# A change to a kernel

A Trainium2 kernel in Tile for eight cores. Each change is traced through the code before it is run; then its result is given, and at the end why.

## The inputs

From the reference program:

~~~python
kernel_name = 'mk_sandwich_d1_jaxref_r4_2120cc'
_drawn_inputs = setup_float32
def setup_float32(seed: int=0):
    np.random.seed(seed)
    _w = jnp.asarray
    def _L0_attn_setup():
        import jax, jax.numpy as jnp
        import numpy as np
        DIM = 512
        HIDDEN = 1024
        BATCH = 4
        SEQ = 512
        key = jax.random.key(0)
        ks = jax.random.split(key, 4)
        scale_in = 1.0 / np.sqrt(DIM)
        scale_out = 1.0 / np.sqrt(HIDDEN)
        return {'x': jax.random.normal(ks[0], (BATCH, SEQ, DIM), dtype=jnp.float32), 'W_in': jax.random.normal(ks[1], (HIDDEN, DIM), dtype=jnp.float32) * scale_in, 'b_in': jnp.zeros((HIDDEN,), dtype=jnp.float32), 'W_out': jax.random.normal(ks[2], (DIM, HIDDEN), dtype=jnp.float32) * scale_out, 'b_out': jnp.zeros((DIM,), dtype=jnp.float32), 'gamma': jnp.ones((HIDDEN,), dtype=jnp.float32), 'beta': jnp.zeros((HIDDEN,), dtype=jnp.float32)}
    _L0_attn_in = _L0_attn_setup()
    def _L0_ffn_setup():
        import jax, jax.numpy as jnp
        import numpy as np
        B, S, H, I = (1, 64, 512, 1536)
        def _quantized_matmul(x, w, scale):
            wq = w.astype(jnp.float8_e4m3fn).astype(x.dtype)
            y = jnp.einsum('bsi,io->bso', x, wq)
            return y * scale
        key = jax.random.key(0)
        ks = jax.random.split(key, 7)
        return {'x': jax.random.normal(ks[0], (B, S, H), dtype=jnp.float32), 'gate_w': jax.random.normal(ks[1], (H, I), dtype=jnp.float32) * 0.02, 'up_w': jax.random.normal(ks[2], (H, I), dtype=jnp.float32) * 0.02, 'down_w': jax.random.normal(ks[3], (I, H), dtype=jnp.float32) * 0.02, 'gate_scale': jax.random.uniform(ks[4], (I,), dtype=jnp.float32, minval=0.5, maxval=1.5), 'up_scale': jax.random.uniform(ks[5], (I,), dtype=jnp.float32, minval=0.5, maxval=1.5), 'down_scale': jax.random.uniform(ks[6], (H,), dtype=jnp.float32, minval=0.5, maxval=1.5)}
    _L0_ffn_in = _L0_ffn_setup()
    _d = {'L0_attn_x': _L0_attn_in['x'], 'L0_attn_W_in': _L0_attn_in['W_in'], 'L0_attn_b_in': _L0_attn_in['b_in'], 'L0_attn_W_out': _L0_attn_in['W_out'], 'L0_attn_b_out': _L0_attn_in['b_out'], 'L0_attn_gamma': _L0_attn_in['gamma'], 'L0_attn_beta': _L0_attn_in['beta'], 'L0_ffn_gate_w': _L0_ffn_in['gate_w'], 'L0_ffn_up_w': _L0_ffn_in['up_w'], 'L0_ffn_down_w': _L0_ffn_in['down_w'], 'L0_ffn_gate_scale': _L0_ffn_in['gate_scale'], 'L0_ffn_up_scale': _L0_ffn_in['up_scale'], 'L0_ffn_down_scale': _L0_ffn_in['down_scale']}
    _x0 = _d['L0_attn_x']
    _d['L0_attn_x'] = jax.random.normal(jax.random.fold_in(jax.random.key(0), 1), (2, 1024, 512), dtype=_x0.dtype)
    del _x0
    return _d
def setup_float32(seed=0):
    import zlib
    import numpy as np
    out = dict(_drawn_inputs(seed))
    spreads = {'L0_attn_b_in': (0.0, 0.1),
     'L0_attn_b_out': (0.0, 0.1),
     'L0_attn_gamma': (1.0, 0.2),
     'L0_attn_beta': (0.0, 0.1)}
    factors = {}
    for name, (base, spread) in spreads.items():
        noise = np.random.default_rng([zlib.crc32(name.encode()), seed]).standard_normal(out[name].shape)
        drawn = base * np.exp(spread * noise) if base else spread * noise
        out[name] = jnp.asarray(drawn.astype(out[name].dtype))
    for name, factor in factors.items():
        out[name] = (out[name] * factor).astype(out[name].dtype)
    return out
def setup_inputs():
    return {k: jnp.asarray(v).astype(jnp.bfloat16) for k, v in setup_float32(0).items()}
~~~

## The kernel

This version passes the check below.

~~~python
import numpy as np
import concourse.bass as bass
from concourse import mybir
from concourse.kernels.custom_comms.operand import get_peer_info
from concourse.libnrt import PhysicalAddress, logical_to_physical_core_id
from concourse.masks import make_identity
BF = mybir.dt.bfloat16
F32 = mybir.dt.float32
I32 = mybir.dt.int32
U16 = mybir.dt.uint16
ACT = mybir.ActivationFunctionType
OP = mybir.AluOpType
L = 8
H = L // 2
WARM = 64
TOK = 256
MEET = 5
HALO = WARM + L
HC = HALO // L
T = HALO + TOK
C = TOK // L
CC = C + 1
TC = HC + C
NS = 4
EPS = 1e-5
NQ = 1536
WORDER = (("d", 0), ("g", 0), ("g", 1), ("d", 1), ("g", 2), ("g", 3), ("d", 2), ("u", 0), ("u", 1), ("d", 3), ("u", 2), ("u", 3))
def input_shard_spec():
    return {}
def kernel(tc, ins, outs):
    nc = tc.nc
    x, out = ins["L0_attn_x"], outs[0]
    xf = x[:, :, :].rearrange("b s d -> (b s) d")
    w_in, w_out = ins["L0_attn_W_in"], ins["L0_attn_W_out"]
    pid_sp = nc.sync.partition_id()
    mask_np = np.ones((8, 128), np.float32)
    mask_np[0] = 0.0
    mask_np[4] = 0.0
    mask_dram = nc.inline_tensor(mask_np)
    with tc.tile_pool(name="const", bufs=1) as cp, tc.tile_pool(name="work", bufs=2) as wp, \
            tc.tile_pool(name="psz", bufs=6, space=bass.MemoryType.PSUM) as ppz, \
            tc.tile_pool(name="psb", bufs=2, space=bass.MemoryType.PSUM) as ppb, \
            tc.manual_schedule():
        def psz(shape, dt, nm):
            return ppz.tile(shape, dt, name=nm, tag="z")
        def psb(shape, dt, nm):
            return ppb.tile(shape, dt, name=nm, tag="b")
        win = [cp.tile([128, 2, 512], BF, name=f"win{i}") for i in range(4)]
        w_in_v = w_in[:, :].rearrange("(g p) d -> p g d", p=128)
        xt = [cp.tile([128, 512], BF, name=f"xt{i}") for i in range(2)]
        xh = cp.tile([HALO, 512], BF, name="xh")
        def half_rows(v, h):
            return v.rearrange("(c h e) d -> h c e d", h=2, e=H)[h]
        for i in range(2):
            nc.scalar.dma_start(out=win[i][:], in_=w_in_v[:, 2 * i:2 * i + 2, :])
        nc.sync.dma_start(out=xt[0][:], in_=half_rows(xf[bass.ds(pid_sp * TOK, TOK), :], 0))
        nc.sync.dma_start(out=xt[1][:], in_=half_rows(xf[bass.ds(pid_sp * TOK, TOK), :], 1))
        hoff = (pid_sp * TOK + (2048 - HALO)) % 2048
        nc.sync.dma_start(out=xh[:], in_=xf[bass.ds(hoff, HALO), :])
        for i in range(2, 4):
            nc.sync.dma_start(out=win[i][:], in_=w_in_v[:, 2 * i:2 * i + 2, :])
        mask = cp.tile([128, 1], F32, name="mask")
        nc.sync.dma_start(out=mask[:], in_=mask_dram[bass.ds(pid_sp, 1), :].rearrange("o p -> p o"))
        wout = cp.tile([128, 4, 1024], BF, name="wout")
        for i in range(2):
            nc.sync.dma_start(out=wout[:, 2 * i:2 * i + 2, :],
                              in_=w_out[256 * i:256 * i + 256, :].rearrange("(k p) h -> p k h", p=128))
        bout = cp.tile([1, 512], BF, name="bout")
        nc.sync.dma_start(out=bout[:], in_=ins["L0_attn_b_out"][:].rearrange("(o d) -> o d", o=1))
        gw = ins["L0_ffn_gate_w"][:, :].rearrange("(k p) i -> p k i", p=128)
        uw = ins["L0_ffn_up_w"][:, :].rearrange("(k p) i -> p k i", p=128)
        dw = ins["L0_ffn_down_w"][:, :].rearrange("(k p) h -> p k h", p=128)
        raw = {}
        dsc = cp.tile([128, 512], BF, name="dsc")
        for nm, k in WORDER:
            t = cp.tile([128, NQ], BF, name=f"raw{nm}{k}")
            if nm == "d":
                nc.sync.dma_start(out=t[:].rearrange("p (a h) -> p a h", a=3), in_=dw[:, 3 * k:3 * k + 3, :])
            else:
                nc.sync.dma_start(out=t[:], in_=(gw if nm == "g" else uw)[:, k, :])
            raw[nm, k] = t
        nc.sync.dma_start(out=dsc[:], in_=ins["L0_ffn_down_scale"][:].rearrange("(o d) -> o d", o=1).broadcast_to([128, 512]))
        ident = cp.tile([128, 128], BF, name="ident")
        make_identity(nc, ident[:])
        vec = cp.tile([48, 128], BF, name="vec")
        for nm, r0, n in (("L0_attn_gamma", 0, 8), ("L0_attn_b_in", 8, 8), ("L0_attn_beta", 16, 8),
                          ("L0_ffn_gate_scale", 24, 12), ("L0_ffn_up_scale", 36, 12)):
            nc.gpsimd.dma_start(out=vec[r0:r0 + n, :], in_=ins[nm][:].rearrange("(g p) -> g p", p=128))
        zero = cp.tile([128, 512], BF, name="zero")
        nc.vector.memset(zero[:], 0.0)
        stall = cp.tile([128, 9, 9], F32, name="stall")
        nc.vector.memset(stall[:], 0.0)
        nc.vector.memset(stall[:, :, 8:9], 512 * EPS)
        mvall = cp.tile([128, 9, 2], F32, name="mvall")
        rsall = cp.tile([128, 9], F32, name="rsall")
        mhalf = cp.tile([128, 1], F32, name="mhalf")
        nc.vector.memset(mhalf[:], -0.5)
        ones = cp.tile([1, 128], BF, name="ones")
        nc.vector.memset(ones[:], 1.0)
        onef = cp.tile([128, 1], F32, name="onef")
        nc.vector.memset(onef[:], 1.0)
        init = cp.tile([128, 2, CC], BF, name="init")
        nc.gpsimd.memset(init[:], 0.0)
        def spin(n, cols=512):
            wu = psz([128, 512], F32, "wu")
            for _ in range(n):
                nc.tensor.matmul(wu[:, :cols], lhsT=zero[:, :128], rhs=zero[:, :cols], start=True, stop=True)
        def stats(src, parts, n):
            nc.vector.bn_stats(out=stall[:parts, n, 0:6], in_=src)
            nc.vector.bn_aggr(out=mvall[:parts, n, :], in_=stall[:parts, n, :])
            nc.gpsimd.tensor_tensor(out=rsall[:parts, n:n + 1], in0=mvall[:parts, n, 1:2], in1=mhalf[:parts, :], op=OP.pow)
        def center(out, src, parts, n):
            nc.vector.tensor_scalar(out=out, in0=src, scalar1=mvall[:parts, n, 0:1], scalar2=rsall[:parts, n:n + 1],
                                    op0=OP.subtract, op1=OP.mult)
        winT = cp.tile([128, 8, 4, 128], BF, name="winT")
        def win_t(g, eng, ps=psb):
            pt = ps([128, 4, 128], BF, "pt")
            for k in range(4):
                nc.tensor.transpose(pt[:, k, :], win[g // 2][:, g % 2, k * 128:(k + 1) * 128], ident[:])
            (nc.vector.tensor_copy if eng is nc.vector else nc.scalar.copy)(winT[:, g, :, :], pt[:])
        xT = cp.tile([128, 4, T], BF, name="xT")
        xTm = xT[:, :, HALO:].rearrange("p k (c h e) -> p k h c e", h=2, e=H)
        def x_t(n, eng, ps=psb):
            parts = srcs[n][1]
            pt = ps([128, 4, 128], BF, "ptx")
            for k in range(4):
                nc.tensor.transpose(pt[:, k, :parts], xns[n][:parts, k * 128:(k + 1) * 128], ident[:parts, :parts])
            copy = nc.vector.tensor_copy if eng is nc.vector else nc.scalar.copy
            if n < 2:
                copy(xTm[:, :, n, :, :], pt[:].rearrange("p k (c e) -> p k c e", e=H))
            else:
                copy(xT[:, :, :HALO], pt[:, :, :HALO])
        srcs = ((xt[0], 128), (xt[1], 128), (xh, HALO))
        xns = [wp.tile([128, 512], BF, name=f"xn{n}") for n in range(3)]
        def bn(n):
            src, parts = srcs[n]
            nc.vector.bn_stats(out=stall[:parts, n, 0:6], in_=src[:, :])
        def agg(n):
            parts = srcs[n][1]
            nc.vector.bn_aggr(out=mvall[:parts, n, :], in_=stall[:parts, n, :])
            nc.gpsimd.tensor_tensor(out=rsall[:parts, n:n + 1], in0=mvall[:parts, n, 1:2], in1=mhalf[:parts, :], op=OP.pow)
        def norm(n):
            src, parts = srcs[n]
            center(xns[n][:parts, :], src[:, :], parts, n)
        spin(5)
        win_t(0, nc.scalar)
        win_t(1, nc.scalar)
        win_t(2, nc.scalar)
        win_t(3, nc.scalar)
        bn(0)
        agg(0)
        bn(2)
        agg(2)
        norm(0)
        bn(1)
        agg(1)
        norm(2)
        norm(1)
        spin(4)
        pv = psb([128, 48], BF, "pv")
        nc.tensor.transpose(pv[:], vec[:], ident[:48, :48])
        vT = cp.tile([128, 48], F32, name="vT")
        nc.vector.tensor_copy(vT[:], pv[:])
        x_t(0, nc.scalar)
        win_t(4, nc.scalar, psz)
        win_t(5, nc.scalar, psz)
        bias = cp.tile([128, 8], F32, name="bias")
        nc.vector.tensor_add(bias[:], vT[:, 8:16], vT[:, 16:24])
        for j in range(2):
            nc.gpsimd.tensor_scalar(out=init[:, j, 0:1], in0=mask[:], scalar1=-1.0, scalar2=1.0, op0=OP.mult, op1=OP.mult)
            nc.gpsimd.tensor_copy(init[:, j, 1:2], mask[:])
        diag = [cp.tile([128, 2, 128], BF, name=f"diag{i}") for i in range(NS)]
        for g in range(8):
            nc.gpsimd.tensor_scalar(out=diag[g // 2][:, g % 2, :], in0=ident[:], scalar1=vT[:, g:g + 1],
                                    scalar2=1.0, op0=OP.mult, op1=OP.mult)
        U = [cp.tile([128, 2, T], BF, name=f"U{i}") for i in range(NS)]
        Uv = [u[:].rearrange("p g (c e) -> p g c e", e=L) for u in U]
        pus = {}
        def u_mm(gs, n):
            for g in gs:
                if g not in pus:
                    pus[g] = psz([128, T], F32, "pu")
                pu, u = pus[g], U[g // 2]
                out = pu[:, HALO:].rearrange("p (c h e) -> p h c e", h=2, e=H)[:, n] if n < 2 else pu[:, :HALO]
                rhs = (lambda k: xTm[:, k, n, :, :]) if n < 2 else (lambda k: xT[:, k, :HALO])
                for k in range(4):
                    nc.tensor.matmul(out, lhsT=winT[:, g, k, :], rhs=rhs(k), start=(k == 0), stop=(k == 3), skip_group_check=True)
                if n == 2:
                    nc.vector.tensor_scalar(out=u[:, g % 2, :HALO], in0=pu[:, :HALO], scalar1=bias[:, g:g + 1], scalar2=mask[:, 0:1],
                                            op0=OP.add, op1=OP.mult)
                elif n == 1:
                    if g % 2:
                        nc.vector.tensor_scalar(out=u[:, g % 2, HALO:], in0=pu[:, HALO:], scalar1=bias[:, g:g + 1], scalar2=None, op0=OP.add)
                    else:
                        nc.scalar.activation(u[:, g % 2, HALO:], pu[:, HALO:], ACT.Identity, bias=bias[:, g:g + 1])
        u_mm((0, 1), 0)
        x_t(2, nc.vector)
        u_mm((2, 3), 0)
        x_t(1, nc.vector)
        u_mm(range(4), 2)
        win_t(6, nc.scalar)
        win_t(7, nc.scalar)
        u_mm(range(4), 1)
        u_mm(range(4, 8), 2)
        u_mm(range(4, 8), 0)
        u_mm(range(4, 8), 1)
        xc = [cp.tile([128, 512], F32, name=f"xc{h}") for h in range(2)]
        vx1 = cp.tile([128, 2], F32, name="vx1")
        nc.gpsimd.tensor_scalar(out=vx1[:], in0=mvall[:, 0:2, 1], scalar1=1.0, scalar2=1.0, op0=OP.add, op1=OP.mult)
        for h in range(2):
            nc.gpsimd.tensor_scalar(out=xc[h][:], in0=xt[h][:], scalar1=mvall[:, h, 0:1], scalar2=2.0 / 512, op0=OP.subtract, op1=OP.mult)
        woT = cp.tile([128, 8, 512], BF, name="woT")
        wot = {}
        def wout_t(g, half):
            if half == 0:
                wot[g] = psb([128, 4, 128], BF, "pto")
            for k in range(2 * half, 2 * half + 2):
                nc.tensor.transpose(wot[g][:, k, :], wout[:, k, g * 128:(g + 1) * 128], ident[:])
            if half:
                nc.vector.tensor_copy(woT[:, g, :], wot[g][:].rearrange("p a b -> p (a b)"))
        def quant(nm, k):
            r = raw[nm, k]
            tag = "d" if nm == "d" else "w"
            m = wp.tile([128, NQ], BF, name="qm" + tag)
            tt = wp.tile([128, NQ], BF, name="qt" + tag)
            yield lambda: nc.vector.tensor_scalar(out=m[:].bitcast(U16), in0=r[:].bitcast(U16), scalar1=0x7F80, scalar2=None, op0=OP.bitwise_and)
            yield lambda: nc.vector.tensor_scalar(out=m[:], in0=m[:], scalar1=2.0 ** -6, scalar2=24.0, op0=OP.max, op1=OP.mult)
            if nm == "d":
                nc.gpsimd.tensor_add(tt[:], r[:], m[:])
                nc.gpsimd.tensor_sub(r[:], tt[:], m[:])
            else:
                yield lambda: nc.vector.tensor_add(tt[:], r[:], m[:])
                yield lambda: nc.vector.tensor_sub(r[:], tt[:], m[:])
        def scale_down(k):
            v = raw["d", k][:].rearrange("p (a h) -> p a h", a=3)
            nc.vector.tensor_tensor(out=v, in0=v, in1=dsc[:].unsqueeze(1).broadcast_to([128, 3, 512]), op=OP.mult)
        def dve_work():
            todo = [quant(nm, k) for nm, k in WORDER]
            active = []
            while todo or active:
                if todo and len(active) < 2:
                    active.append(todo.pop(0))
                q = active.pop(0)
                op = next(q, None)
                if op:
                    yield op
                    active.append(q)
            for k in range(4):
                yield lambda k=k: scale_down(k)
        st0 = [cp.tile([128, 2, CC], BF, name=f"st{i}") for i in range(NS)]
        S = [[cp.tile([128, 2, CC, H], BF, name=f"S{h}_{i}") for i in range(NS)] for h in range(2)]
        AHEAD = 2
        def run(steps, after=None):
            zs = {}
            def prefill(n):
                if n < len(steps):
                    i, c0, cols, e, _, _ = steps[n]
                    zs[n] = psz([128, 2, CC], F32, "z")
                    nc.tensor.matmul(zs[n][:, :, :cols], lhsT=ident[:], rhs=Uv[i][:, :, c0:c0 + cols, e], start=True, stop=False,
                                     skip_group_check=True)
            for n in range(AHEAD):
                prefill(n)
            for n, (i, c0, cols, e, src, dst) in enumerate(steps):
                z = zs.pop(n)
                for j in range(2):
                    nc.tensor.matmul(z[:, j, :cols], lhsT=diag[i][:, j, :], rhs=src(j), start=False, stop=True, skip_group_check=True)
                nc.scalar.activation(dst, z[:, :, :cols], ACT.Tanh)
                prefill(n + AHEAD)
                if after:
                    after(n)
        def main_pass(lo, first):
            steps = []
            for t in range(L):
                h, e = divmod(t, H)
                for i in range(NS):
                    if e:
                        src = (lambda j, i=i, h=h, e=e: S[h][i][:, j, lo:, e - 1])
                    elif h:
                        src = (lambda j, i=i: S[0][i][:, j, lo:, H - 1])
                    else:
                        src = (lambda j, i=i: first(i, j))
                    steps.append((i, WARM // L + lo, CC - lo, t, src, S[h][i][:, :, lo:, e]))
            return steps
        pys = [None, None]
        def y_part(h, g):
            if g < 0:
                nc.tensor.matmul(pys[h][:], lhsT=ones[:], rhs=bout[:], start=True, stop=False)
            else:
                nc.tensor.matmul(pys[h][:], lhsT=S[h][g // 2][:, g % 2, 1:, :], rhs=woT[:, g, :], start=False, stop=(g == 7))
        steps = []
        cur = [init for _ in range(NS)]
        early = [cp.tile([128, 2, CC], BF, name=f"early{i}") for i in range(NS)]
        for k in range(WARM):
            for i in range(NS):
                nt = st0[i] if k == WARM - 1 else early[i] if k == WARM - L + MEET else wp.tile([128, 2, CC], BF, name=f"s{i}")
                steps.append((i, k // L, CC, k % L, (lambda j, t=cur[i]: t[:, j, :]), nt[:]))
                cur[i] = nt
        steps += main_pass(0, lambda i, j: st0[i][:, j, :])
        recv = [nc.dram_tensor(f"recv{h}", [8, 128, 512], BF) for h in range(2)]
        work = dve_work()
        def filler(n):
            k, i = divmod(n, NS)
            if i == NS - 1:
                if 2 <= k < 18:
                    wout_t((k - 2) // 2, k % 2)
                if k >= 18 or k % 2 == 0:
                    op = next(work, None)
                    if op:
                        op()
            if k == WARM + MEET:
                meet(i)
            if k == WARM + MEET + 1 and i == 0:
                edge_sum()
            if k == WARM + L - 1 and i == NS - 1:
                edge_up()
            if k >= WARM + H:
                m = n - (WARM + H) * NS
                if m == 0:
                    pys[0] = psb([128, 512], F32, "py")
                if m < 9:
                    y_part(0, m - 1)
        apart = cp.tile([128, NS, 2, C], BF, name="apart")
        edge = cp.tile([128, 1], F32, name="edge")
        flag0 = cp.tile([1, 1], F32, name="flag0")
        def meet(i):
            nc.vector.tensor_tensor(out=apart[:, i], in0=early[i][:, :, 1:], in1=S[MEET // H][i][:, :, :C, MEET % H], op=OP.not_equal)
        def edge_sum():
            nc.vector.tensor_reduce(out=edge[:], in_=apart[:].rearrange("p i g c -> p (i g c)"), axis=mybir.AxisListType.X, op=OP.add)
        def edge_up():
            pe = psz([1, 1], F32, "pe")
            nc.tensor.matmul(pe[:], lhsT=onef[:], rhs=edge[:], start=True, stop=True)
            nc.vector.tensor_copy(flag0[:], pe[:])
        def flagged(f):
            return nc.values_load(f[:].bitcast(I32), min_val=0, max_val=0x7FFFFFFF) > 0
        run(steps, filler)
        unmet = flagged(flag0)
        for op in work:
            op()
        D = cp.tile([128, NS, 2, C], BF, name="D")
        flag = cp.tile([1, 1], F32, name="flag")
        dabs = cp.tile([128, NS * 2 * C], BF, name="dabs")
        dsum = cp.tile([128, 1], F32, name="dsum")
        def differ(i, c0):
            nc.gpsimd.tensor_sub(D[:, i, :, c0:], st0[i][:, :, 1 + c0:], S[1][i][:, :, c0:C, H - 1])
        def flag_sum():
            nc.scalar.activation(dabs[:], D[:].rearrange("p i g c -> p (i g c)"), ACT.Abs, accum_out=dsum[:])
        def flag_up():
            pf = psz([1, 1], F32, "pf")
            nc.tensor.matmul(pf[:], lhsT=dsum[:], rhs=onef[:], start=True, stop=True)
            nc.scalar.copy(flag[:], pf[:])
        warm = cp.tile([128, 1], F32, name="warm")
        nc.scalar.activation(warm[:], mhalf[:], ACT.Silu)
        pys[1] = psb([128, 512], F32, "py")
        for g in range(-1, 6):
            y_part(1, g)
        res = [cp.tile([128, 512], BF, name=f"res{h}") for h in range(2)]
        x1 = [cp.tile([128, 512], F32, name=f"x1{i}") for i in range(2)]
        f = [cp.tile([128, 12, 128], BF, name=f"f{h}") for h in range(2)]
        hT = [[cp.tile([128, 2, 128], BF, name=f"hT{h}_{a}") for a in range(2)] for h in range(2)]
        hn = [[cp.tile([128, 256], BF, name=f"hn{h}_{a}") for a in range(2)] for h in range(2)]
        cov = cp.tile([128, 2], F32, name="cov")
        v2 = cp.tile([128, 2], F32, name="v2")
        mr = cp.tile([128, 2], F32, name="mr")
        m2 = cp.tile([128, 2], F32, name="m2")
        r2 = cp.tile([128, 2], F32, name="r2")
        def mid(h):
            n = 3 + h
            one = slice(h, h + 1)
            r, my = rsall[:, n:n + 1], mvall[:, n, 0:1]
            nc.vector.bn_stats(out=stall[:, n, 0:6], in_=pys[h][:])
            nc.vector.bn_aggr(out=mvall[:, n, :], in_=stall[:, n, :])
            nc.gpsimd.tensor_tensor(out=r, in0=mvall[:, n, 1:2], in1=mhalf[:], op=OP.pow)
            yield
            junk = wp.tile([128, 512], BF, name="junk")
            nc.vector.tensor_tensor_reduce(out=junk[:], in0=pys[h][:], in1=xc[h][:], scale=1.0, scalar=0.0, op0=OP.mult, op1=OP.add,
                                           accum_out=cov[:, one])
            yield
            nc.vector.scalar_tensor_tensor(out=v2[:, one], in0=r, scalar=-EPS, in1=cov[:, one], op0=OP.mult, op1=OP.add)
            nc.vector.tensor_scalar(out=v2[:, one], in0=v2[:, one], scalar1=r, scalar2=vx1[:, one], op0=OP.mult, op1=OP.add)
            nc.gpsimd.tensor_tensor(out=r2[:, one], in0=v2[:, one], in1=mhalf[:], op=OP.pow)
            nc.gpsimd.tensor_tensor(out=mr[:, one], in0=my, in1=r, op=OP.mult)
            nc.vector.scalar_tensor_tensor(out=x1[h][:], in0=pys[h][:], scalar=r, in1=xt[h][:], op0=OP.mult, op1=OP.add)
            nc.vector.tensor_scalar(out=m2[:, one], in0=my, scalar1=r, scalar2=mvall[:, h, 0:1], op0=OP.mult, op1=OP.add)
            yield
            for a in range(2):
                nc.vector.tensor_scalar(out=hn[h][a][:], in0=x1[h][:, 256 * a:256 * a + 256], scalar1=m2[:, one], scalar2=r2[:, one],
                                        op0=OP.subtract, op1=OP.mult)
            yield
            for a in range(2):
                pt = psz([128, 2, 128], BF, "pth")
                for k in range(2):
                    nc.tensor.transpose(pt[:, k, :], hn[h][a][:, k * 128:(k + 1) * 128], ident[:])
                (nc.vector.tensor_copy if a and h else nc.scalar.copy)(hT[h][a][:], pt[:])
        def shift(h):
            nc.gpsimd.tensor_scalar(out=x1[h][:], in0=x1[h][:], scalar1=mr[:, h:h + 1], scalar2=1.0, op0=OP.subtract, op1=OP.mult)
        def mids():
            first, other = mid(0), mid(1)
            next(first)
            yield
            next(first)
            next(first)
            next(first)
            next(other)
            yield first, other
        def again(n):
            for _ in range(n):
                for i in range(NS):
                    nc.vector.tensor_copy(st0[i][:, :, 1:], S[1][i][:, :, :C, H - 1])
                run(main_pass(1, lambda i, j: st0[i][:, j, 1:]))
        def recheck():
            for i in range(NS):
                differ(i, 1)
            flag_sum()
            flag_up()
            return flagged(flag)
        def from_the_start():
            pid = nc.partition_id()
            for i in range(NS):
                nc.vector.memset(S[1][i][:, :, 0, H - 1], 0.0)
            with tc.For_i(0, pid % 4 + 1) as b:
                rows = xf[bass.ds((pid // 4) * 1024 + b * TOK, TOK), :]
                for h in range(2):
                    nc.sync.dma_start(out=xt[h][:], in_=half_rows(rows, h))
                for h in range(2):
                    bn(h)
                    agg(h)
                    norm(h)
                    x_t(h, nc.scalar, psz)
                pus.clear()
                for g in range(8):
                    u_mm((g,), 0)
                    u_mm((g,), 1)
                with tc.For_i(0, C) as _:
                    again(1)
                for i in range(NS):
                    nc.vector.tensor_copy(S[1][i][:, :, 0, H - 1], S[1][i][:, :, C, H - 1])
        stages = mids()
        next(stages)
        for g in range(6, 8):
            y_part(1, g)
        first, other = next(stages)
        with tc.If(unmet):
            for i in range(NS):
                differ(i, 0)
            again(1)
            with tc.If(recheck()):
                again(4)
                with tc.If(recheck()):
                    from_the_start()
            for h in range(2):
                for g in range(-1, 8):
                    y_part(h, g)
            redo = mids()
            next(redo)
            next(redo)
        spin(4)
        next(first, None)
        next(other)
        def gate_up(h, j):
            pgu = psz([128, 2, 128], F32, "pgu")
            for a, nm in enumerate(("g", "u")):
                for k in range(4):
                    nc.tensor.matmul(pgu[:, a, :], lhsT=raw[nm, k][:, j * 128:(j + 1) * 128], rhs=hT[h][k // 2][:, k % 2, :],
                                     start=(k == 0), stop=(k == 3))
            sg = wp.tile([128, 128], BF, name="sg")
            nc.scalar.activation(sg[:], pgu[:, 0, :], ACT.Silu, scale=vT[:, 24 + j:25 + j])
            nc.vector.scalar_tensor_tensor(out=f[h][:, j, :], in0=pgu[:, 1, :], scalar=vT[:, 36 + j:37 + j], in1=sg[:],
                                           op0=OP.mult, op1=OP.mult)
        def down(h):
            pd = psb([128, 512], F32, "pd")
            for k in range(12):
                nc.tensor.matmul(pd[:], lhsT=f[h][:, k, :], rhs=raw["d", k // 3][:, (k % 3) * 512:(k % 3 + 1) * 512],
                                 start=(k == 0), stop=(k == 11))
            return pd
        def tail(h, pd):
            stats(pd[:], 128, 7 + h)
            y = wp.tile([128, 512], F32, name="y2")
            for a in (slice(0, 256), slice(256, 512)):
                center(y[:, a], pd[:, a], 128, 7 + h)
            for a in (slice(0, 256), slice(256, 512)):
                nc.vector.tensor_add(res[h][:, a], y[:, a], x1[h][:, a])
        of = out[:, :, :].rearrange("b s d -> (b s) d").rearrange("(r c h e) d -> h c e r d", r=8, h=2, e=H)
        ob = out[:, :, :].rearrange("b s d -> (b s) d").rearrange("(c h e) d -> h c (e d)", h=2, e=H)
        def gather(cc, h):
            engines = [mybir.EngineType.Pool, mybir.EngineType.SP] + ([mybir.EngineType.Activation] if h else [])
            for arm in tc.SwitchCoreId(engines):
                rank = arm.logical % 8
                pa = [PhysicalAddress.from_phys(logical_to_physical_core_id(arm.logical - rank + r, arm.node_id_4), node_id=arm.node_id_4)
                      for r in range(8)]
                if rank:
                    to = get_peer_info(arm.pa, pa[0])
                    cc.remote_dma(recv[h][rank], res[h][:], remote_sem=cc.sems[h], pid=to.peer_pid,
                                  routing_id=to.peer_routing_id, dma_engine_mask=to.peer_dma_mask)
                else:
                    cc.wait_entry_barrier(synchronizes=[recv[h][:]])
                    n = sum(bin(get_peer_info(pa[r], pa[0]).peer_dma_mask).count("1") for r in range(1, 8))
                    cc.wait_inc(cc.sems[h], n, acquire=[recv[h][:]])
                    nc.sync.dma_start(out=of[h, :, :, 0, :], in_=res[h][:])
                    for a, b in ((1, 4), (4, 8)):
                        (nc.scalar if h and a == 1 else nc.sync).dma_start(out=ob[h, a * C:b * C, :], in_=recv[h][a:b].rearrange("r (c e) d -> (r c) (e d)", e=H))
        with tc.collective(replica_groups=[list(range(8))], shared_outs=[recv[0][:], recv[1][:]], sems=2) as cc:
            for j in range(12):
                gate_up(0, j)
                if j in (0, 1, 4):
                    next(other, None)
            shift(0)
            shift(1)
            for j in range(2):
                gate_up(1, j)
            pd = down(0)
            for j in range(2, 6):
                gate_up(1, j)
            tail(0, pd)
            gather(cc, 0)
            for j in range(6, 12):
                gate_up(1, j)
            pd = down(1)
            tail(1, pd)
            gather(cc, 1)
~~~

## The check

Each version is built for the chip and then run in the instruction-level simulator with its race detector on. The run must end, and the outputs must be finite and agree with the reference within bounds. A version can fail by a data race, a semaphore race, a deadlock, NaN or inf, wrong values, a read of memory that it has not written, or a refusal by the build. The simulator fills memory that was never written with NaN and refuses most reads of bytes that still belong to an earlier tile. Tile gives a tile its slot at its first write; tiles of one tag take their slots in the order in which the code first writes them, while other ready work may be reordered; a deadlock over slots is found when the kernel is built.

## Change 1, to the kernel above

~~~diff
--- before.py
+++ after.py
@@ -14,7 +14,7 @@
 H = L // 2
 WARM = 64
 TOK = 256
-MEET = 5
+MEET = 4
 HALO = WARM + L
 HC = HALO // L
 T = HALO + TOK
@@ -91,6 +91,9 @@
         stall = cp.tile([128, 9, 9], F32, name="stall")
         nc.vector.memset(stall[:], 0.0)
         nc.vector.memset(stall[:, :, 8:9], 512 * EPS)
+        ystall = cp.tile([128, 2, 15], F32, name="ystall")
+        nc.vector.memset(ystall[:], 0.0)
+        nc.vector.memset(ystall[:, :, 14:15], 512 * EPS)
         mvall = cp.tile([128, 9, 2], F32, name="mvall")
         rsall = cp.tile([128, 9], F32, name="rsall")
         mhalf = cp.tile([128, 1], F32, name="mhalf")
@@ -282,11 +285,14 @@
                     steps.append((i, WARM // L + lo, CC - lo, t, src, S[h][i][:, :, lo:, e]))
             return steps
         pys = [None, None]
-        def y_part(h, g):
-            if g < 0:
-                nc.tensor.matmul(pys[h][:], lhsT=ones[:], rhs=bout[:], start=True, stop=False)
-            else:
-                nc.tensor.matmul(pys[h][:], lhsT=S[h][g // 2][:, g % 2, 1:, :], rhs=woT[:, g, :], start=False, stop=(g == 7))
+        HALVES = (slice(0, 256), slice(256, 512))
+        def y_bias(h):
+            nc.tensor.matmul(pys[h][:], lhsT=ones[:], rhs=bout[:], start=True, stop=False, skip_group_check=True)
+        def y_main(h):
+            for a in HALVES if h == 0 else (slice(0, 512),):
+                for g in range(8):
+                    nc.tensor.matmul(pys[h][:, a], lhsT=S[h][g // 2][:, g % 2, 1:, :], rhs=woT[:, g, a], start=False, stop=(g == 7),
+                                     skip_group_check=True)
         steps = []
         cur = [init for _ in range(NS)]
         early = [cp.tile([128, 2, CC], BF, name=f"early{i}") for i in range(NS)]
@@ -311,14 +317,12 @@
                 meet(i)
             if k == WARM + MEET + 1 and i == 0:
                 edge_sum()
-            if k == WARM + L - 1 and i == NS - 1:
+            if k == WARM + MEET + 2 and i == NS - 1:
                 edge_up()
-            if k >= WARM + H:
-                m = n - (WARM + H) * NS
-                if m == 0:
-                    pys[0] = psb([128, 512], F32, "py")
-                if m < 9:
-                    y_part(0, m - 1)
+            if k in (WARM + 1, WARM + 2) and i == 1:
+                h = k - WARM - 1
+                pys[h] = psb([128, 512], F32, "py")
+                y_bias(h)
         apart = cp.tile([128, NS, 2, C], BF, name="apart")
         edge = cp.tile([128, 1], F32, name="edge")
         flag0 = cp.tile([1, 1], F32, name="flag0")
@@ -330,10 +334,13 @@
             pe = psz([1, 1], F32, "pe")
             nc.tensor.matmul(pe[:], lhsT=onef[:], rhs=edge[:], start=True, stop=True)
             nc.vector.tensor_copy(flag0[:], pe[:])
-        def flagged(f):
-            return nc.values_load(f[:].bitcast(I32), min_val=0, max_val=0x7FFFFFFF) > 0
         run(steps, filler)
-        unmet = flagged(flag0)
+        unmet = nc.alloc_registers("unmet")
+        def load_unmet(on):
+            for r in unmet:
+                if (r.engine == mybir.EngineType.DVE) == on:
+                    nc.reg_load(r, flag0[:].bitcast(I32))
+        load_unmet(False)
         for op in work:
             op()
         D = cp.tile([128, NS, 2, C], BF, name="D")
@@ -350,15 +357,16 @@
             nc.scalar.copy(flag[:], pf[:])
         warm = cp.tile([128, 1], F32, name="warm")
         nc.scalar.activation(warm[:], mhalf[:], ACT.Silu)
-        pys[1] = psb([128, 512], F32, "py")
-        for g in range(-1, 6):
-            y_part(1, g)
+        for h in range(2):
+            y_main(h)
         res = [cp.tile([128, 512], BF, name=f"res{h}") for h in range(2)]
         x1 = [cp.tile([128, 512], F32, name=f"x1{i}") for i in range(2)]
         f = [cp.tile([128, 12, 128], BF, name=f"f{h}") for h in range(2)]
         hT = [[cp.tile([128, 2, 128], BF, name=f"hT{h}_{a}") for a in range(2)] for h in range(2)]
         hn = [[cp.tile([128, 256], BF, name=f"hn{h}_{a}") for a in range(2)] for h in range(2)]
         cov = cp.tile([128, 2], F32, name="cov")
+        cov2 = cp.tile([128, 2, 2], F32, name="cov2")
+        junk = cp.tile([128, 512], BF, name="junk")
         v2 = cp.tile([128, 2], F32, name="v2")
         mr = cp.tile([128, 2], F32, name="mr")
         m2 = cp.tile([128, 2], F32, name="m2")
@@ -367,20 +375,26 @@
             n = 3 + h
             one = slice(h, h + 1)
             r, my = rsall[:, n:n + 1], mvall[:, n, 0:1]
-            nc.vector.bn_stats(out=stall[:, n, 0:6], in_=pys[h][:])
-            nc.vector.bn_aggr(out=mvall[:, n, :], in_=stall[:, n, :])
+            def covar(k):
+                a = HALVES[k]
+                nc.vector.tensor_tensor_reduce(out=junk[:, a], in0=pys[h][:, a], in1=xc[h][:, a], scale=1.0, scalar=0.0, op0=OP.mult,
+                                               op1=OP.add, accum_out=cov2[:, h, k:k + 1])
+            nc.vector.bn_stats(out=ystall[:, h, 0:6], in_=pys[h][:, HALVES[0]])
+            covar(0)
+            nc.vector.bn_stats(out=ystall[:, h, 6:12], in_=pys[h][:, HALVES[1]])
+            nc.vector.bn_aggr(out=mvall[:, n, :], in_=ystall[:, h, :])
             nc.gpsimd.tensor_tensor(out=r, in0=mvall[:, n, 1:2], in1=mhalf[:], op=OP.pow)
             yield
-            junk = wp.tile([128, 512], BF, name="junk")
-            nc.vector.tensor_tensor_reduce(out=junk[:], in0=pys[h][:], in1=xc[h][:], scale=1.0, scalar=0.0, op0=OP.mult, op1=OP.add,
-                                           accum_out=cov[:, one])
+            covar(1)
+            nc.vector.tensor_tensor(out=cov[:, one], in0=cov2[:, h, 0:1], in1=cov2[:, h, 1:2], op=OP.add)
             yield
             nc.vector.scalar_tensor_tensor(out=v2[:, one], in0=r, scalar=-EPS, in1=cov[:, one], op0=OP.mult, op1=OP.add)
+            nc.vector.tensor_scalar(out=m2[:, one], in0=my, scalar1=r, scalar2=mvall[:, h, 0:1], op0=OP.mult, op1=OP.add)
             nc.vector.tensor_scalar(out=v2[:, one], in0=v2[:, one], scalar1=r, scalar2=vx1[:, one], op0=OP.mult, op1=OP.add)
             nc.gpsimd.tensor_tensor(out=r2[:, one], in0=v2[:, one], in1=mhalf[:], op=OP.pow)
             nc.gpsimd.tensor_tensor(out=mr[:, one], in0=my, in1=r, op=OP.mult)
-            nc.vector.scalar_tensor_tensor(out=x1[h][:], in0=pys[h][:], scalar=r, in1=xt[h][:], op0=OP.mult, op1=OP.add)
-            nc.vector.tensor_scalar(out=m2[:, one], in0=my, scalar1=r, scalar2=mvall[:, h, 0:1], op0=OP.mult, op1=OP.add)
+            for a in HALVES:
+                nc.vector.scalar_tensor_tensor(out=x1[h][:, a], in0=pys[h][:, a], scalar=r, in1=xt[h][:, a], op0=OP.mult, op1=OP.add)
             yield
             for a in range(2):
                 nc.vector.tensor_scalar(out=hn[h][a][:], in0=x1[h][:, 256 * a:256 * a + 256], scalar1=m2[:, one], scalar2=r2[:, one],
@@ -412,7 +426,7 @@
                 differ(i, 1)
             flag_sum()
             flag_up()
-            return flagged(flag)
+            return nc.values_load(flag[:].bitcast(I32), min_val=0, max_val=0x7FFFFFFF) > 0
         def from_the_start():
             pid = nc.partition_id()
             for i in range(NS):
@@ -436,10 +450,9 @@
                     nc.vector.tensor_copy(S[1][i][:, :, 0, H - 1], S[1][i][:, :, C, H - 1])
         stages = mids()
         next(stages)
-        for g in range(6, 8):
-            y_part(1, g)
         first, other = next(stages)
-        with tc.If(unmet):
+        load_unmet(True)
+        with tc.If(nc.snap(unmet, donate=True, min_val=0, max_val=0x7FFFFFFF) > 0):
             for i in range(NS):
                 differ(i, 0)
             again(1)
@@ -448,12 +461,12 @@
                 with tc.If(recheck()):
                     from_the_start()
             for h in range(2):
-                for g in range(-1, 8):
-                    y_part(h, g)
+                y_bias(h)
+                y_main(h)
             redo = mids()
             next(redo)
             next(redo)
-        spin(4)
+        spin(3)
         next(first, None)
         next(other)
         def gate_up(h, j):
~~~

### Trace

1. Hunks in order.
 - `MEET = 4`: moves the step saved in `early` and the main-pass step compared with it.
 - `ystall` [128,2,15] F32: const pool, 120 bytes per partition, three DVE memsets' worth of setup (two added lines).
 - `y_part` becomes `y_bias`/`y_main`; `HALVES` splits columns of `pys[0]`; PSUM tag "b", one bank each.
 - `filler`: `edge_up` moves to k = 70; both `pys` tiles and their bias matmuls move to k = 65 and 66.
 - `flagged` is removed; `alloc_registers`, `reg_load` and `snap` replace it, the DVE load apart.
 - All of `y_main` runs after the `warm` activation.
 - `cov2` and a single `junk` go into the const pool; the "junk" tag leaves `wp`.
 - `mid` works in halves; `m2` moves up; `x1` is written in halves.
 - The calls before and in the `If` change; `spin(4)` becomes `spin(3)`.

2. MEET arithmetic. The saving test is `k == WARM - L + MEET` = 60, phase 60 % 8 = 4, chunk offset 60 // 8 = 7. `meet(i)` fires at k = 68, main step t = 4, whose destination is `S[1][i][:, :, lo:, 0]`; the read is `S[MEET // H]` = `S[1]`, index `MEET % H` = 0. Main offset is WARM // L = 8, so `early` column 1+c and S column c both use chunk 8+c. The bytes match in meaning, and `after(n)` follows that step's Tanh in the trace, so each is written first. A mismatch only takes the `If`, which recomputes. With one step less of warm-up that branch is marginally more likely. It is still a correct branch: `differ`, `again` and `recheck` are independent of MEET.

3. Edge flag. `meet` writes `apart` at k = 68, i = 0..3. `edge_sum` at k = 69, i = 0 follows all four. `edge_up` at k = 70, i = 3 follows `edge_sum`. At that point the live "z" tiles are the one just read by Tanh and two prefilled, plus "pe": 4 of 6 slots. PE may stall on the DVE reduce, but the DVE work ahead of it (`quant`, `meet`) needs nothing from later PE work. No cycle.

4. PSUM tag "b", two slots. `wout_t` uses it for k = 2..17, g = 0..7; every `wot[g]` ends in a `tensor_copy` into `woT`. At k = 65 `pys[0]` takes the slot of `wot[6]`, at k = 66 `pys[1]` that of `wot[7]`; both were read about 48 steps earlier. The next request is `pd` in `down(0)`. `pys[0]` is last read by `mid(0)` and the `If` body, both traced before. `down(1)` needs `pys[1]`, whose last reader is `mid(1)`'s x1 step, reached at `gate_up(0, 0)`. The rescue path uses only psz: `x_t(h, nc.scalar, psz)`. Does any "b" tile open in between? `win_t(6..7)` and `pv` are far earlier, so no slot deadlock.

5. Accumulation bits. `y_bias(h)`: one matmul, M = 128, N = 512, `start=True`: clears the bank's bits, then sets them over 512 columns and four quadrants. `y_main(0)`: for columns 0:256, g = 0 has `start=False` and adds; g = 7 has stop, which the Trainium skill's PSUM page says has no observable effect. Columns 256:512 then add onto the bias too. No later start hits that bank before the `If`; inside, `y_bias` restarts it. `skip_group_check=True` is on both calls, covering the long open group. The eight g values use the whole of `woT`, previously and now. Sums are bias plus eight products in each half.

6. Does DVE read half 0 while PE writes half 1 of the same bank? `pys[0]` is 512 F32 = 2048 bytes, one bank, and a collision there would be an error on disjoint columns too. `bn_stats(... in_=pys[h][:, HALVES[0]])` is traced after both `y_main` calls. Tile orders any same-bank pair from two engines within one tensor, so the read waits for the last PE write to that tensor, not just its half. The `pys[1]` matmuls are in another bank. In the `If`, `y_bias` again overwrites after the DVE reads; the same tracking orders it.

7. Statistics. `ystall[:, h, :]` holds five triplets: 0:6 from 256 columns (two of 128), 6:12 likewise, 12:15 = (0, 0, 512·EPS). The old row was two triplets of 256 plus the same extra one. Total count 512, so the variance still carries +EPS. Index 14 is the third member of the fifth triplet, as 8 was of the third. The two memsets write all 15 columns before use. Order in `mid`: both `bn_stats` precede `bn_aggr`.

8. Covariance. `covar(0)` fills `cov2[:, h, 0:1]`, `covar(1)` fills `cov2[:, h, 1:2]`, then one `tensor_tensor` adds them into `cov[:, one]` before v2 reads it. One PSUM input, one SBUF input: legal. `junk` is one tile written by DVE only, never read; overlapping writes are on one engine and tracked. `m2` needs `my`, `r` and `mvall[:, h, 0:1]`, all made before the first yield; moving it over v2 changes nothing.

9. Generator positions. `mid` still has four yields. `next(stages)` brings `first` to yield 1; the second brings it to 4 and `other` to 1. After the `If`: `first` transposes, `other` goes to 2, then to 3, 4 and the end at j = 0, 1, 4. `redo` stops at the same places, so `cov2[:, 1, 0:1]` is refreshed when the `If` runs. `hn[h][a]` reads x1 after both halves.

10. Registers. `load_unmet(False)` loads four engines' registers from `flag0`; `load_unmet(True)` the DVE one, before `snap`. `flag0` is written once, at k = 70, and is not rewritten: `recheck` uses `flag`. Every engine therefore branches on one value. The load names `flag0` as an SBUF read, so the DVE write is a tracked dependence. `snap` follows every load and no register is rewritten afterwards. The internals of `alloc_registers` and the `r.engine` attribute are not printed; nothing shown contradicts them.

11. Space: +120 and +16 bytes, and `junk` 1024 replaces two slots of 1024; the pools shrink. `spin(3)` only drops a dead matmul.

12. No fault remains. The riskiest access is the half-bank `bn_stats` read of `pys[0]`, closed by being traced after `y_main` together with Tile's same-bank ordering. The second risk is the split register loading, whose builder calls are unseen. The forecast is that the version passes.

Verdict before the run: it passes the check (chance of passing: 83 in 100).

### Result

The version passed the check.

## Why change 1 passed

A near version deadlocked:

~~~text
concourse.bass_interp.DeadlockException: Deadlock detected!
Tile junk_3598 (needed by I-2366, BassTileConditionalBlock from kernel.py::456) is waiting for a slot of tag 'junk' (without tag= or offset=, a tile's tag is its name) of pool 'work' (bufs=2); only 1 of that tag's slots is held (by junk_2358), but this control-flow block can't start until as many are free as its body uses.
If the tiles on a line above must be live at the same time, raise bufs= for their tag or give some of them another tag.
Core 0, ins I-3622, InstMatmult from kernel.py::107 deadlocked waiting for instruction I-2541, InstMatmult from kernel.py::354 to start in instruction I-3622
[cut]
~~~

From that version to this one:

~~~diff
--- before.py
+++ after.py
@@ -92,4 +92,7 @@
         nc.vector.memset(stall[:], 0.0)
         nc.vector.memset(stall[:, :, 8:9], 512 * EPS)
+        ystall = cp.tile([128, 2, 15], F32, name="ystall")
+        nc.vector.memset(ystall[:], 0.0)
+        nc.vector.memset(ystall[:, :, 14:15], 512 * EPS)
         mvall = cp.tile([128, 9, 2], F32, name="mvall")
         rsall = cp.tile([128, 9], F32, name="rsall")
@@ -285,8 +288,7 @@
         HALVES = (slice(0, 256), slice(256, 512))
         def y_bias(h):
-            for a in HALVES:
-                nc.tensor.matmul(pys[h][:, a], lhsT=ones[:], rhs=bout[:, a], start=True, stop=False, skip_group_check=True)
+            nc.tensor.matmul(pys[h][:], lhsT=ones[:], rhs=bout[:], start=True, stop=False, skip_group_check=True)
         def y_main(h):
-            for a in HALVES:
+            for a in HALVES if h == 0 else (slice(0, 512),):
                 for g in range(8):
                     nc.tensor.matmul(pys[h][:, a], lhsT=S[h][g // 2][:, g % 2, 1:, :], rhs=woT[:, g, a], start=False, stop=(g == 7),
@@ -365,7 +367,5 @@
         cov = cp.tile([128, 2], F32, name="cov")
         cov2 = cp.tile([128, 2, 2], F32, name="cov2")
-        ystall = cp.tile([128, 2, 15], F32, name="ystall")
-        nc.vector.memset(ystall[:], 0.0)
-        nc.vector.memset(ystall[:, :, 14:15], 512 * EPS)
+        junk = cp.tile([128, 512], BF, name="junk")
         v2 = cp.tile([128, 2], F32, name="v2")
         mr = cp.tile([128, 2], F32, name="mr")
@@ -376,5 +376,4 @@
             one = slice(h, h + 1)
             r, my = rsall[:, n:n + 1], mvall[:, n, 0:1]
-            junk = wp.tile([128, 512], BF, name="junk")
             def covar(k):
                 a = HALVES[k]
~~~

The place most easily broken is the scratch tile of `mid` across `tc.If`. `mids` runs `first` to its fourth yield and `other` to its first before the `If`. `other` has then run `covar(0)`; its `covar(1)` follows the `If`, at `next(other)`. So its junk is live across the block.

The body repeats this through `redo`: `covar(0)` runs in `mid(0)` and in `mid(1)`, so a per-call tile means two in the body. In the near version, `junk = wp.tile([128, 512], BF, name="junk")` gave each `mid` call its own tile of tag 'junk', with bufs=2. The message states the rule: the block cannot start until as many slots are free as its body uses. One slot was held by junk_2358, likely `mid(1)`'s. Its release needs `covar(1)`, queued behind the block, which waits for that release.

Here `junk = cp.tile([128, 512], BF, name="junk")` is made once, before `mid`. All calls write that one tile, so the block asks for no junk slot, and its writes, all on nc.vector, are never read. The earlier passing kernel made its work-pool junk after the first yield: `other` held none across the `If`, and the body made only one. The near version got no program to a chip.

The trace in hindsight. The pass followed, but no step weighed the slots that an `If` body needs. Step 4 counted only PSUM tag "b". Step 8 came nearest, with "`junk` is one tile written by DVE only, never read", and step 9 has the yield positions that matter; neither joins them to the block's demand. One count is false: step 1 has "three DVE memsets' worth of setup", while two memsets of `ystall` are added. Step 10's "four engines' registers" rests on the unprinted `alloc_registers`; the pass settles that the split loading builds and runs in the simulator, and that step 4 missed no slot deadlock there.

To carry over. When the first write of a scratch tile moves ahead of a yield in a generator that is suspended across a `tc.If`, count the tag's slots held over the block plus those its body uses against bufs. A single tile made beforehand removes the demand.
